# A change to a kernel

A Trainium2 kernel in raw Bass. Each change is traced through the code before it is run; then its result is given, and at the end why.

## The inputs

From the reference program:

~~~python
kernel_name = 'mk_prb_d2_jaxref_r4_0341c4'
~~~

The reference program's inputs, by name, type and shape:

~~~text
L0_attn_hidden_states: float32 [1, 4096, 256]
L0_attn_c_attn_w: float32 [256, 768]
L0_attn_c_attn_b: float32 [768]
L0_attn_c_proj_w: float32 [256, 256]
L0_attn_c_proj_b: float32 [256]
L0_ffn_kernel: bfloat16 [256, 256]
L0_ffn_input_scale: float32 [1]
L0_ffn_kernel_scale: float32 [1]
L0_ffn_bias: bfloat16 [256]
L1_attn_Wqkv: float32 [256, 768]
L1_attn_Wproj: float32 [256, 256]
L1_ffn_n1_w: float32 [256]
L1_ffn_n2_w: float32 [256]
L1_ffn_wq: float32 [256, 256]
L1_ffn_wk: float32 [256, 256]
L1_ffn_wv: float32 [256, 256]
L1_ffn_wo: float32 [256, 256]
L1_ffn_qn_w: float32 [16]
L1_ffn_kn_w: float32 [16]
L1_ffn_gate_w: float32 [4, 256]
L1_ffn_e0_up: float32 [512, 256]
L1_ffn_e0_down: float32 [256, 512]
L1_ffn_e1_w1: float32 [512, 256]
L1_ffn_e1_w2: float32 [512, 256]
L1_ffn_e1_down: float32 [256, 512]
L1_ffn_e2_l1: float32 [512, 256]
L1_ffn_e2_l2: float32 [512, 512]
L1_ffn_e2_l3: float32 [512, 512]
L1_ffn_e2_l4: float32 [256, 512]
L1_ffn_e3_down: float32 [256, 256]
L1_ffn_e3_up: float32 [512, 256]
L1_ffn_e3_out: float32 [256, 512]
~~~

## The kernel

This version passes the check below. Parts that the changes do not touch are left out, as marked.

~~~python
from contextlib import ExitStack
import numpy as np
import concourse.bass as bass
from concourse import mybir
F32 = mybir.dt.float32
BF16 = mybir.dt.bfloat16
F16 = mybir.dt.float16
U32 = mybir.dt.uint32
F32R = mybir.dt.float32r
ALU = mybir.AluOpType
ACT = mybir.ActivationFunctionType
AX = mybir.AxisListType
P = 128
TOKENS, DIM = 4096, 256
HEADS, HEAD_DIM = 16, 16
STRIP = 512
STRIPS = TOKENS // STRIP
BLOCKS = STRIP // P
DC = DIM // P
GROUP = 4
GROUPS = HEADS // GROUP
GCOL = 32
# ... lines 23 to 30 left out
NSTR = TOKENS // STRIDE
# ... lines 32 to 60 left out
def _build(nc, ctx, d, out):
# ... lines 62 to 99 left out
    with ExitStack() as st1:
# ... lines 101 to 177 left out
        def embed_pe():
# ... lines 179 to 189 left out
            for s in range(STRIPS):
                high_low = xt[s % 2]
                pe.wait_ge(xt_split, s + 1)
                for b in range(BLOCKS):
                    tok = slice(b * P, (b + 1) * P)
# ... lines 195 to 280 left out
        def embed_dve():
# ... lines 282 to 350 left out
            for s in range(STRIPS):
                vt = ves[s % 2]
                for half in range(2):
# ... lines 354 to 356 left out
                    for i in range(2):
                        b = 2 * half + i
                        dve.tensor_tensor(
                            vt[:, b, :].rearrange("p (h n) -> p h n", n=GCOL)[:, :, 0:HEAD_DIM],
# ... lines 361 to 377 left out
                    m.then_inc(part_low_set, 1)
                if s + 1 < STRIPS:
                    low(s + 1)
                for half in range(2):
                    y = ys[half]
                    dve.wait_ge(y_copied, 2 * s + half + 1)
                    chain.then(dve.tensor_tensor(y[:], y[:], bias8[:].unsqueeze(1).broadcast_to([P, 2, DIM]), ALU.add))
                    chain.settle()
                    dve.wait_ge(based, s + 1)
                    x_half = xs[s % 3][:, 2 * half:2 * half + 2, :]
                    dve.tensor_tensor(x_half, x_half, y[:], ALU.add).then_inc(summed, 1)
                if s + 1 < STRIPS:
                    quantise(s + 1)
        def embed_pool():
            pool.memset(ones[:], 1.0).then_inc(ones_filled, 1)
            for tile in ves:
                pool.memset(tile[:], 1.0).then_inc(ones_set, 1)
            def base(s):
                pool.wait_ge(normed, s + 1)
                x = xs[s % 3]
                for b in range(BLOCKS):
                    m = pool.tensor_tensor(x[:, b, :], x[:, b, :], bproj[:], ALU.add)
                m.then_inc(based, 1)
            pool.wait_ge(weights_in, 7 * 16)
            base(0)
            for s in range(STRIPS):
                if s + 1 < STRIPS:
                    base(s + 1)
        embed_sp()
        embed_pe()
        embed_act()
        embed_dve()
        embed_pool()
        stage_end([(gemm8_done, 2 * STRIPS), (y_copied, 2 * STRIPS), (summed, 2 * STRIPS), (part_low_set, 2 * STRIPS), (ones_stored, 16),
                   (v_stored[0], 64 * 4), (v_stored[1], 64 * 4), (parts_stored, 32 * STRIPS),
                   (base_stored[0], 16 * 3), (base_stored[1], 16 * 3), (base_stored[2], 16 * 2)])
    queries_in, ao_stored = [sem(f"queries_in{i}") for i in range(8)], [sem(f"aos_stored{i}") for i in range(2)]
    pv_copied, negated = sem("pv_copied"), sem("negated")
    def attend(jobs, stage, splits, past):
        sparse = jobs == (0,)
        held = 4 if sparse else 8
        groups = [(a, g) for a in jobs for g in range(GROUPS)]
        units = [(a, g, j if n % 2 == 0 else STRIPS - 1 - j) for n, (a, g) in enumerate(groups) for j in range(STRIPS)]
        sizes = [NSTR // P + 1 if sparse else BLOCKS * (j + 1) for _, _, j in units]
        ends = list(np.cumsum(sizes).tolist())
        total = ends[-1]
        def tiles_of(n):
            j = units[n][2]
            if sparse:
                return [("strided", 2 * i + odd, b) for i in range(PAIRS) for b in range(BLOCKS) for odd in range(2)] + [
                    ("local", odd, b) for b in range(0, BLOCKS, 2) for odd in range(2)]
            return [(kc, 2 * i + odd, b) for kc in range(j + 1) for i in range(PAIRS) for b in range(BLOCKS) for odd in range(2)]
        def lead(n):
            if sparse:
                return sizes[0] + 2
            if n >= len(units) - STRIPS:
                return sizes[n] + 4
            return min(max(sizes) + 4, 10 + int((2 * BLOCKS * (ends[n] - sizes[n])) ** 0.5))
        order = []
        ahead = [(n, t) for n in range(len(units)) for t in tiles_of(n)]
        at = 0
        def emit_tiles(goal):
            nonlocal at
            while at < min(goal, len(ahead)):
                n, tile = ahead[at]
                first_tile = at == 0 or ahead[at - 1][0] != n
                if first_tile:
                    order.append(("queries", n + 1, None))
                order.append(("tile", n, tile))
                of_unit = at - 4 * (ends[n] - sizes[n])
                if of_unit == 5 and n >= 1:
                    order.append(("hand", n - 1, None))
                at += 1
                if at == 4 * ends[n]:
                    order.append(("negate", n, None))
                    if n == len(units) - 1:
                        order.append(("hand", n, None))
        for n in range(len(units)):
            emit_tiles(4 * (ends[n] - sizes[n] + lead(n)))
            emit_tiles(4 * ends[n] + 6)
# ... lines 458 to 473 stand in the diff
            if kind in ("tile", "hand", "out"):
                side_at[kind, n, what] = len(side_at)
        with ExitStack() as st:
            keys_in, values_in, str_in = ([sem(f"{k}_{stage}_in{i}") for i in range(2)] for k in ("keys", "values", "strided"))
            first_keys_in = sem(f"first_keys_{stage}_in")
            masks_in, bias_set = sem(f"masks_{stage}_in"), sem(f"after_bias_{stage}_set")
            side_filled, side_freed = sem(f"side_filled_{stage}"), sem(f"side_freed_{stage}")
            scored, exp_done, weighed = (sem(f"{k}_{stage}") for k in ("scored", "exp_done", "weighed"))
            split_done = sem(f"split_{stage}")
            compacted = sem("strided_keys_set") if sparse else None
            keys = [sbuf(st, f"keys_{stage}_{i}", [P, PAIRS, TOKENS], F32R) for i in range(2)]
            values = [sbuf(st, f"values_{stage}_{i}", [P, TOKENS // P, GROUP * GCOL]) for i in range(2)]
            queries = [sbuf(st, f"queries_{stage}_{i}", [P, PAIRS, STRIP], F32R) for i in range(held)]
            probs = [sbuf(st, f"probs_{stage}_{i}", [P, 2, STRIP]) for i in range(6)]
            maxes = [sbuf(st, f"maxes_{stage}_{i}", [P, GROUP * BLOCKS, STRIPS]) for i in range(2)]
            neg = sbuf(st, f"neg_{stage}", [P, GROUP * BLOCKS])
            neg_parts = [sbuf(st, f"neg_parts_{stage}_{i}", [P, 2, MROWS, PAIRS, BLOCKS], F32R) for i in range(2)]
            neg_rows = [sbuf(st, f"neg_rows_{stage}_{i}", [MROWS * GROUP * BLOCKS, P], F32R) for i in range(2)]
            outs = [sbuf(st, f"outs_{stage}_{i}", [P, STRIP]) for i in range(2)]
            recips = [sbuf(st, f"recips_{stage}_{i}", [P, BLOCKS, GROUP]) for i in range(2)]
            aos = [sbuf(st, f"aos_{stage}_{i}", [P, BLOCKS, GROUP * HEAD_DIM]) for i in range(2)]
            masks = []
            masked_scores = [sbuf(st, f"masked_scores_{stage}_{i}", [P, STRIP]) for i in range(2)]
            if not sparse:
                causal_add = sbuf(st, "causal_add", [P, STRIP], BF16)
                eye2 = sbuf(st, "eye2_bf", [P, 2, P], BF16)
                tri_key2 = sbuf(st, "tri_key2", [P, 2, P], BF16)
                halves = [(eye2, "c_ident_bf"), (tri_key2, "c_tri_key")]
            if sparse:
                after_add = sbuf(st, "after_add", [P, 2 * NSTR - P // STRIDE], F16)
                str_keys = [sbuf(st, f"str_keys_{i}", [P, PAIRS, NSTR], F32R) for i in range(2)]
                str_values = [sbuf(st, f"str_values_{i}", [P, NSTR // P, GROUP * GCOL]) for i in range(2)]
                mask_q = sbuf(st, "mask_q", [P, P // STRIDE], F16)
                eye2 = sbuf(st, "eye2_h", [P, 2, P], F16)
                mask_k2 = sbuf(st, "mask_k2", [P, 2, 2 * P * STRIDE - STRIP], F16)
                after_bias = sbuf(st, "after_bias", [P, 1])
                tri0_q2 = sbuf(st, "tri0_q2", [P, 2, P], F16)
                tri0_k2 = sbuf(st, "tri0_k2", [P, 2, P], F16)
                masks = [(mask_q, "c_mask_q")]
                halves = [(eye2, "c_ident_h"), (mask_k2, "c_mask_k"), (tri0_q2, "c_tri0_q"), (tri0_k2, "c_tri0_k")]
            mask_loads = len(masks) + 2 * len(halves) + 4
            def load_keys(queue, group, tokens, loaded):
                a, g = groups[group]
                for odd in range(2):
                    for i, (_, part) in enumerate(TERMS):
                        src = parts_d[a][part][DIM + g * GROUP * HEAD_DIM:DIM + (g + 1) * GROUP * HEAD_DIM, tokens]
                        first_row = odd * HALF + i * HEAD_DIM
                        queue.dma_start(keys[group % 2][first_row:first_row + HEAD_DIM, :, tokens].bitcast(F32),
                                        src.rearrange("(h o e) t -> o e h t", o=2, e=HEAD_DIM)[odd]).then_inc(loaded, 16)
            def load_values(queue, group):
                a, g = groups[group]
                queue.dma_start(values[group % 2][:], v_d[a][g].rearrange("(b p) n -> p b n", p=P)).then_inc(values_in[group % 2], 16)
                if sparse:
                    queue.dma_start(str_values[group % 2][:], v_d[a][g].rearrange("(c p e) n -> p c e n", p=P, e=STRIDE)
                                    [:, :, STRIDE - 1, :]).then_inc(str_in[group % 2], 16)
            def attend_sp():
                def load_queries(n):
                    a, g, j = units[n]
                    if n >= held:
                        sp.wait_ge(weighed, ends[n - held])
                    for odd in range(2):
                        for i, (part, _) in enumerate(TERMS):
                            src = parts_d[a][part][g * GROUP * HEAD_DIM:(g + 1) * GROUP * HEAD_DIM, j * STRIP:(j + 1) * STRIP]
                            first_row = odd * HALF + i * HEAD_DIM
                            sp.dma_start(queries[n % held][first_row:first_row + HEAD_DIM, :, :].bitcast(F32),
                                         src.rearrange("(h o e) t -> o e h t", o=2, e=HEAD_DIM)[odd]).then_inc(queries_in[n % 8], 16)
                def load_split(i):
                    tiles, loaded, chunks = splits
                    src, high, _ = chunks[i]
                    if i >= 2:
                        sp.wait_ge(split_done, i - 1)
                    sp.dma_start(tiles[i % 2][:, 0:high.shape[1]], src).then_inc(loaded[i % 2], 16)
                for tile, name in masks:
                    sp.dma_start(tile[:], d[name]).then_inc(masks_in, 16)
                for tile, name in halves:
                    for odd in range(2):
                        sp.dma_start(tile[odd * HALF:(odd + 1) * HALF, :, :], d[name][:, 0:tile.shape[2]].rearrange("(a r) n -> r a n", r=HALF)).then_inc(masks_in, 16)
                for tile in keys:
                    for odd in range(2):
                        first_row = odd * HALF + TROWS
                        sp.dma_start(tile[first_row:first_row + MROWS, :, :].bitcast(F32), ones_d).then_inc(masks_in, 16)
                if sparse:
                    load_keys(sp, 0, slice(0, TOKENS), first_keys_in)
                    load_queries(0)
                else:
                    load_keys(sp, 0, slice(0, STRIP), first_keys_in)
                    load_queries(0)
                for kind, n, what in order:
# ... lines 562 to 565 left out
                    elif kind == "hand":
                        sp.wait_ge(side_freed, side_at[kind, n, what] + 1)
# ... lines 568 to 571 left out
                    elif kind == "out":
                        a, g, j = units[n]
                        sp.wait_ge(side_freed, side_at[kind, n, what] + 1)
                        cols = slice(g * GROUP * HEAD_DIM, (g + 1) * GROUP * HEAD_DIM)
                        sp.dma_start(rows_of(ao_d[a], j)[:, :, cols], aos[n % 2][:]).then_inc(ao_stored[n % 2], 16)
            def wait_keys(n):
                group = n // STRIPS
                if group == 0:
                    pe.wait_ge(first_keys_in, 96)
                    if not sparse and n >= 1:
                        pe.wait_ge(keys_in[0], 96)
                else:
                    pe.wait_ge(keys_in[group % 2], 96 * (group // 2 + (1 if group % 2 or not sparse else 0)))
            def attend_pe():
                def rows(h, n):
                    return slice(h % 2 * HALF, h % 2 * HALF + n)
                def add_masks(banks, mask, start, stop):
                    for part in range(2):
                        for odd, bank in banks:
                            own = slice(odd * HALF, (odd + 1) * HALF)
# ... lines 592 to 595 left out
                    return m
                pe.wait_ge(masks_in, 16 * mask_loads)
                for kind, n, what in order:
                    if kind not in ("tile", "hand", "out", "unit", "score", "weigh"):
                        continue
                    a, g, j = units[n]
                    k, q = keys[n // STRIPS % 2], queries[n % held]
                    v = values[n // STRIPS % 2]
                    if kind in ("tile", "hand", "out"):
                        e = side_at[kind, n, what]
                        bank = psum[:, 5 + e % 3, :]
                        if e >= 3:
                            pe.wait_ge(side_freed, e - 2)
                    if kind == "tile":
                        kc, h, b = what
                        if what == tiles_of(n)[0]:
                            pe.wait_ge(queries_in[n % 8], 128 * ((past + n) // 8) + 96)
                            wait_keys(n)
                            if sparse:
                                pe.wait_ge(compacted, 2 * (n // STRIPS + 1))
                        if kc == "strided":
                            m = pe.matmul(bank, q[rows(h, TROWS), h // 2, b * P:(b + 1) * P], str_keys[n // STRIPS % 2][rows(h, TROWS), h // 2, :],
                                          start=True, stop=True)
                        elif kc == "local":
                            add_masks([(h, bank)], tri0_q2, True, False)
                            for i in range(PAIRS):
                                for block in (b, b + 1):
                                    own, col = j * STRIP + block * P, (2 * i + block - b) * P
                                    m = pe.matmul(bank[:, col:col + P], q[rows(h, TROWS), i, block * P:(block + 1) * P],
                                                  k[rows(h, TROWS), i, own:own + P], start=False, stop=(i == PAIRS - 1 and block > b))
                        else:
                            width = (b + 1) * P if kc == j else STRIP
                            m = pe.matmul(bank[:, 0:width], q[rows(h, TROWS), h // 2, b * P:(b + 1) * P],
                                          k[rows(h, TROWS), h // 2, kc * STRIP:kc * STRIP + width], start=True, stop=True)
                        m.then_inc(side_filled, 1)
                    elif kind == "hand":
                        pe.wait_ge(negated, past + n + 1)
                        pe.transpose(bank[0:MROWS * GROUP * BLOCKS, 0:P], neg_parts[n % 2][:].bitcast(F32).rearrange("p o s h b -> p (o s h b)"),
                                     ident[:]).then_inc(side_filled, 1)
                    elif kind == "out":
                        pe.wait_ge(pv_copied, past + n + 1)
                        for b in range(BLOCKS):
                            m = pe.transpose(bank[:, b * P:(b + 1) * P], outs[n % 2][:, b * P:(b + 1) * P], ident[:])
                        m.then_inc(side_filled, 1)
                    elif kind == "unit":
                        pe.wait_ge(queries_in[n % 8], 128 * ((past + n) // 8 + 1))
                    elif kind == "score":
                        m_at, c, h = what
                        i = 2 * m_at + h // 2
                        at2 = 2 * (i % 2)
                        if h % 2 == 0 and i >= 2:
                            pe.wait_ge(exp_done, i - 1)
                        if h % 2 == 0:
                            continue
                        pair = [psum[:, at2, :], psum[:, at2 + 1, :]]
                        if not sparse:
                            diagonal = c >= BLOCKS * j
                            first_col = max(0, c - BLOCKS * j) * P
                            for odd in range(2):
                                own, full = rows(odd, SROWS), pair[odd]
                                m = pe.matmul(full[:, first_col:STRIP], k[own, h // 2, c * P:(c + 1) * P], q[own, h // 2, first_col:STRIP],
                                              start=True, stop=not diagonal)
                            if diagonal:
                                m = add_masks([(odd, full[:, first_col:first_col + P]) for odd, full in enumerate(pair)], tri_key2, False, True)
                        elif c < NSTR // P:
                            before = j * STRIP - c * P * STRIDE
                            partly = -STRIP < before < P * STRIDE
                            for odd in range(2):
                                own, full = rows(odd, SROWS), pair[odd]
                                m = pe.matmul(full, str_keys[n // STRIPS % 2][own, h // 2, c * P:(c + 1) * P], q[own, h // 2, :],
                                              start=True, stop=not partly)
                            if partly:
                                m = add_masks(list(enumerate(pair)), mask_k2[:, :, before:before + STRIP], False, True)
                        else:
                            add_masks(list(enumerate(pair)), tri0_k2, True, False)
                            for b in range(BLOCKS):
                                at = j * STRIP + b * P
                                for odd, full in enumerate(pair):
                                    own = rows(odd, SROWS)
                                    m = pe.matmul(full[:, b * P:(b + 1) * P], k[own, h // 2, at:at + P], q[own, h // 2, b * P:(b + 1) * P],
# ... lines 676 to 683 stand in the diff
                            if n >= 1:
# ... lines 685 to 703 stand in the diff
                        act.wait_ge(first_keys_in, 96)
                        act.wait_ge(masks_in, 16 * mask_loads)
                    else:
                        act.wait_ge(keys_in[group % 2], 96 * (group // 2 + group % 2))
                    if group >= 2:
                        act.wait_ge(weighed, ends[STRIPS * (group - 1) - 1])
                    for odd in range(2):
                        own = slice(odd * HALF, odd * HALF + SROWS)
                        act.activation(str_keys[group % 2][own, :, :], keys[group % 2][own, :, STRIDE - 1::STRIDE].bitcast(F32),
                                       ACT.Copy).then_inc(compacted, 1)
                if sparse:
                    compact(0)
                    act.wait_ge(bias_set, 1)
                for n, (a, g, j) in enumerate(units):
                    if sparse and n % STRIPS == STRIPS - 3 and n // STRIPS + 1 < len(groups):
                        compact(n // STRIPS + 1)
                    for c in range(sizes[n]):
                        m_at = ends[n] - sizes[n] + c
                        first_col = 0 if sparse else max(0, c - BLOCKS * j) * P
                        hidden = sparse and c < NSTR // P and j * STRIP - c * P * STRIDE <= -STRIP
                        extra = {"bias": after_bias[:, 0:1]} if hidden else {}
                        for half in range(2):
                            i = 2 * m_at + half
                            at2 = 2 * (i % 2)
                            act.wait_ge(scored, i + 1)
                            if i >= 6 and half == 0:
                                act.wait_ge(weighed, m_at - 2)
                            act.activation(probs[i % 6][:, :, first_col:STRIP], psum[:, at2:at2 + 2, first_col:STRIP],
                                           ACT.Exp, scale=SCALE, **extra).then_inc(exp_done, 1)
                    act.wait_ge(weighed, ends[n])
                    if n >= 2:
                        act.wait_ge(side_filled, side_at["out", n - 2, None] + 1)
                    act.activation(outs[n % 2][:], psum[:, 4, :], ACT.Copy).then_inc(pv_copied, 1)
            def attend_dve():
                if sparse:
                    dve.memset(after_bias[:], NEG0 * SCALE).then_inc(bias_set, 1)
                    chain.then(dve.memset(after_add[:, 0:NSTR - P // STRIDE], 0.0))
                    chain.then(dve.memset(after_add[:, NSTR:], NEG0))
                    dve.wait_ge(masks_in, 16 * mask_loads)
                    chain.then(dve.tensor_copy(after_add[:, NSTR - P // STRIDE:NSTR], mask_q[:]))
                else:
                    chain.then(dve.memset(causal_add[:], 0.0))
                    chain.settle()
                    chain.then(dve.tensor_copy(causal_add[:, STRIP - P:STRIP], tri_query[:]))
                chain.settle()
                for kind, n, what in order:
                    if kind == "tile":
                        kc, h, b = what
                        a, g, j = units[n]
                        e = side_at[kind, n, what]
                        bank, mx = psum[:, 5 + e % 3, :], maxes[n % 2]
                        dve.wait_ge(side_filled, e + 1)
                        if kc in ("strided", j):
                            width, mask = STRIP, None
                            if kc == "strided":
                                first = (STRIPS * BLOCKS - 1 - BLOCKS * j - b) * P // STRIDE
                                mask = after_add[:, first:first + NSTR]
                            else:
                                width = (b + 1) * P
                                mask = causal_add[:, STRIP - width:STRIP]
                            if e >= 2:
                                dve.wait_ge(side_freed, e - 1)
                            m = dve.tensor_tensor_reduce(out=masked_scores[e % 2][:, 0:width], in0=bank[:, 0:width], in1=mask, scale=1.0, scalar=-3e38,
                                                         op0=ALU.add, op1=ALU.max,
                                                         accum_out=mx[:, h * BLOCKS + b, 0:1] if sparse else mx[:, h * BLOCKS + b, kc:kc + 1])
                        elif kc == "local":
                            m = dve.tensor_reduce(mx[:].rearrange("p (h o b) s -> p o h b s", o=2, b=BLOCKS)[:, h, :, b:b + 2, 1],
                                                  bank.rearrange("p (h b n) -> p h b n", h=PAIRS, b=2), AX.X, ALU.max)
                        else:
                            m = dve.tensor_reduce(mx[:, h * BLOCKS + b, kc:kc + 1], bank, AX.X, ALU.max)
                        m.then_inc(side_freed, 1)
                    elif kind == "negate":
                        a, g, j = units[n]
                        mx, n3 = maxes[n % 2], neg_parts[n % 2]
                        dve.wait_ge(side_freed, side_at["tile", n, tiles_of(n)[-1]] + 1)
                        if n >= 2:
                            dve.wait_ge(side_filled, side_at["hand", n - 2, None] + 1)
                        high = n3[:, :, 0].rearrange("p o h b -> p h o b")
                        low = n3[:, :, 1].rearrange("p o h b -> p h o b")
                        negs = neg[:].rearrange("p (h o b) -> p h o b", o=2, b=BLOCKS)
                        chain.then(dve.tensor_reduce(neg[:], mx[:, :, 0:2 if sparse else j + 1], AX.X, ALU.max, negate=True))
# ... lines 785 to 788 left out
                    elif kind == "hand":
                        e = side_at[kind, n, what]
# ... lines 791 to 794 left out
                    elif kind == "out":
                        e = side_at[kind, n, what]
# ... lines 797 to 805 left out
            def attend_pool():
                tiles, loaded, chunks = splits
                def load(group):
                    if group == 1:
                        pool.wait_ge(weighed, ends[0])
                    else:
                        pool.wait_ge(weighed, ends[STRIPS * (group - 1) - 1])
                    load_keys(pool, group, slice(0, TOKENS), keys_in[group % 2])
                    load_values(pool, group)
                if not sparse:
                    load_keys(pool, 0, slice(STRIP, TOKENS), keys_in[0])
# ... lines 817 to 831 left out
            stage_end([(side_freed, len(side_at)), (side_filled, len(side_at)), (weighed, total), (pv_copied, past + len(units)),
# ... lines 833 to 836 left out
    attend((0,), "sparse", (stage3, [sem(f"stage3_in{i}") for i in range(2)], [
# ... lines 838 to 840 left out
    with middle_early, ExitStack() as st3:
# ... lines 842 to 882 left out
        parts_order.append((STRIPS - 1, 2))
# ... lines 884 to 897 left out
        for s in range(STRIPS):
            if s + 1 < STRIPS:
                root_order += [("ln", s + 1), ("rms", s + 1)]
            if s >= 1:
                root_order.append(("heads", s - 1))
        root_order.append(("heads", STRIPS - 1))
# ... lines 904 to 948 left out
        def middle_pe():
# ... lines 950 to 984 left out
            def project(s, a, weight):
                xt = xts[a - 1]
                pe.wait_ge(x_split, 2 * s + a)
                for b in range(BLOCKS):
                    tok = slice(b * P, (b + 1) * P)
# ... lines 990 to 1109 left out
        def middle_dve():
# ... lines 1111 to 1191 left out
            def make_lows(s, a):
# ... lines 1193 to 1196 left out
                for half in range(2):
                    dve.wait_ge(part_high_set, 2 * k + half + 1)
                    fs = slice(2 * half, 2 * half + 2)
# ... lines 1200 to 1280 left out
    with ExitStack() as st5:
# ... lines 1282 to 1308 left out
        for name, n_in, n_out, first_col in (
                ("e0_down", HID, DIM, MASKED), ("e2_l2", HID, HID, 0), ("e1_down", HID, DIM, MASKED), ("e3_down", DIM, DIM, 0),
                ("e2_l3", HID, HID, 0), ("e3_up", DIM, HID, 0), ("e2_l4", HID, DIM, MASKED), ("e3_out", HID, DIM, MASKED)):
            late_chunks += matrix(st5, name, d["L1_ffn_" + name], n_in, n_out, first_col)
# ... lines 1313 to 1318 left out
        for name, _, _, n_out, _, gate in layers:
            first_h.append(first_h[-1] + n_out * (2 if gate else 1))
            first_g.append(first_g[-1] + n_out)
# ... lines 1322 to 1326 left out
        for s in range(STRIPS):
# ... lines 1328 to 1331 left out
            if s + 1 < STRIPS:
                o_order.append(("router", s + 1, 0))
# ... lines 1334 to 1718 left out
~~~

## The check

Each version is built for the chip and then run in the instruction-level simulator with its race detector on. The run must end, and the outputs must be finite and agree with the reference within bounds. A version can fail by a data race, a semaphore race, a deadlock, NaN or inf, wrong values, a read of memory that it has not written, or a refusal by the build. The simulator fills memory that was never written with NaN and refuses most reads of bytes that still belong to an earlier tile.

## Change 1, to the kernel above

~~~diff
--- before.py
+++ after.py
@@ -458,16 +458,16 @@
             order.append(("unit", n, None))
             for c in range(sizes[n]):
                 m = ends[n] - sizes[n] + c
-                emit_tiles(4 * (m + lead(n)) + 2)
                 for h in range(GROUP):
                     order.append(("score", n, (m, c, h)))
-                    if n >= 1 and c == 1 and h == 3:
-                        order.append(("out", n - 1, None))
-                    if h % 2 == 1:
-                        emit_tiles(4 * (m + lead(n)) + (2, 4)[h // 2])
-                if c >= 1:
-                    order.append(("weigh", n, (m - 1, c - 1)))
-            order.append(("weigh", n, (m, c)))
+                if n >= 1 and c == 1:
+                    order.append(("out", n - 1, None))
+                for half in range(2):
+                    emit_tiles(4 * (m + lead(n)) + 2 * half + 2)
+                    if c >= 1:
+                        order.append(("weigh", n, (m - 1, c - 1, half)))
+            order.append(("weigh", n, (m, c, 0)))
+            order.append(("weigh", n, (m, c, 1)))
         order.append(("out", len(units) - 1, None))
         side_at = {}
         for kind, n, what in order:
@@ -676,8 +676,8 @@
                                                   start=False, stop=(b == BLOCKS - 1))
                         m.then_inc(scored, 1)
                     else:
-                        m_at, c = what
-                        if c == 0:
+                        m_at, c, half = what
+                        if c == 0 and half == 0:
                             pe.wait_ge(values_in[n // STRIPS % 2], 16 * (n // STRIPS // 2 + 1))
                             if sparse:
                                 pe.wait_ge(str_in[n // STRIPS % 2], 16 * (n // STRIPS // 2 + 1))
@@ -685,19 +685,24 @@
                                 pe.wait_ge(pv_copied, past + n)
                         pe.wait_ge(exp_done, 2 * m_at + 2)
                         local = sparse and c == NSTR // P
-                        for b in (range(BLOCKS) if local else (None,)):
+                        first_col = max(half * STRIP // 2, 0 if sparse else (c - BLOCKS * j) * P)
+                        last_col = (half + 1) * STRIP // 2
+                        if first_col >= last_col:
+                            continue
+                        for b in (range(first_col // P, last_col // P) if local else (None,)):
                             for h in range(GROUP):
                                 own_rows = slice(h * GCOL, (h + 1) * GCOL)
                                 if local:
                                     cols, vt = slice(b * P, (b + 1) * P), v[:, BLOCKS * j + b, own_rows]
                                 elif sparse:
-                                    cols, vt = slice(0, STRIP), str_values[n // STRIPS % 2][:, c, own_rows]
+                                    cols, vt = slice(first_col, last_col), str_values[n // STRIPS % 2][:, c, own_rows]
                                 else:
-                                    cols, vt = slice(max(0, c - BLOCKS * j) * P, STRIP), v[:, c, own_rows]
+                                    cols, vt = slice(first_col, last_col), v[:, c, own_rows]
                                 m = pe.matmul(psum[own_rows, 4, cols], vt, probs[(2 * m_at + h // 2) % 6][:, h % 2, cols],
                                               start=(c == 0), stop=(c == sizes[n] - 1 and b in (None, BLOCKS - 1)),
                                               skip_group_check=True)
-                        m.then_inc(weighed, 1)
+                        if half == 1:
+                            m.then_inc(weighed, 1)
             def attend_act():
                 def compact(group):
                     if group == 0:
~~~

### Trace

1. The hunks, in order.
 - Hunk 1 (`order` building): the tile emission that came before the scores and between them moves after all four `score` entries. `out` for n-1 follows the scores of c == 1. Each `weigh` entry becomes two, with a `half` of 0 or 1. It touches the positions in `order` and so `side_at`, banks 5 to 7, `side_filled` and `side_freed`.
 - Hunk 2 (`attend_pe`, weigh): unpacks `m_at, c, half`; the waits on `values_in`, `str_in` and `pv_copied` run only for c == 0 and half == 0.
 - Hunk 3: column range per half, `continue` on an empty range, local blocks split 0-1 and 2-3, and `weighed` raised only at half 1. It touches PSUM bank 4, `probs`, `weighed`, and the `start`/`stop` flags.

2. Hunk 1, emission goals. For a given c the old goals were 4(m+lead)+2 twice over, then +4. The new ones are +2 for half 0 and +4 for half 1. The last goal per c is unchanged, so every tile is still emitted. The tiles of unit n, with hand n, still come before `unit` n through `emit_tiles(4 * ends[n] + 6)`. For a middle unit that goal reaches `of_unit` 5 of unit n+1, where `("hand", n, None)` is appended; the last unit appends its own hand. The step closes on those two lines.

3. Do score, exp and weigh deadlock with tiles later in PE order? Score m with h = 2 has i = 2m+1 and waits `exp_done` 2m, meaning both exps of m-1. The first exp of m-1 waits `weighed` at (m-1)-2 = m-3. PE has already issued weigh m-2 during the previous trip, so `weighed` can reach m-1. For m = 3, score waits `exp_done` 6, whose exps need at most `weighed` 0. Tiles wait `side_freed` e-2, which DVE raises in the same side order. No tile moves ahead of something it needs; closed by `act.wait_ge(weighed, m_at - 2)`.

4. `out` n-1 waits `pv_copied` past+n. ACT makes that copy after `weighed` ends[n-1], and both halves of the final weigh of n-1 precede unit n in `order`. So the wait can be met. `weigh` c = 0 of unit n comes after that `out` and waits the same `pv_copied` value before overwriting bank 4. Both ends of the c loop agree, since every unit has at least two chunks: causal sizes are at least 4, and sparse has the strided chunks plus one.

5. Hunk 2: can half 0 of c = 0 be skipped, losing its waits? The waits stand above the `continue`. For c == 0 the causal term is (0 - 4j)·128, at most 0, so the range is 0:256 in any case. Half 1 follows in the same PE stream. The value and `pv_copied` waits therefore cover both.

6. Hunk 3, `weighed`. Causal, j = 0, sizes 4, half 0: c = 0 gives 0:256, c = 1 gives 128:256, c = 2 and c = 3 give 256:256 and 384:256, both skipped. Half 1: 256:512, 256:512, 256:512, 384:512. Half 1 is never empty, so `m` is defined and `weighed` rises once per c. The Trainium skill's TensorE page says matmuls start and complete in program order, so the increment on half 1's last matmul also covers half 0. The total stays `total`, and reuse of `probs` stays guarded.

7. Operands. The moving slice is 256 or 128 columns of `probs`, the output is the same columns of bank 4 on 32 partitions, and the stationary slice is unchanged. Local b is 0-1 then 2-3, with columns inside the half. `probs` columns below the causal first column are not written by the exp and not read here, since `first_col` takes the maximum of both bounds. No unwritten read arises. `stop` for half 0 is absent at the causal end, but already before the change the last causal chunk reached only columns 384:512, and `skip_group_check=True` stands on the call; the PSUM page also says `last_mm` has no observable effect.

8. `start=(c == 0)`. Does it still open exactly one accumulation per quadrant? Take h = 0, rows 0:32, bank 4. Previously c == 0 issued one matmul for this quadrant over 0:512 with `start=True`. Now half 0 issues one with `start=True` over 0:256, and half 1 issues another with `start=True` over 256:512 in the same bank and quadrant. The Trainium skill's PSUM page says a `first_mm` matmul clears the written bits over the whole 2 KiB bank of each quadrant it writes, whichever columns it writes, and leaves the data. It also warns that two groups open in one bank and quadrant cannot both use it.

9. Following bits for sparse unit 0. After c = 0 half 0, bits of columns 0:256 are set and hold chunk 0's sum. After c = 0 half 1, bits 0:256 are clear and 256:512 are set. At c = 1 half 0, `start` is False, the bits of 0:256 are clear, so the matmul overwrites chunk 0's contribution and sets the bits. If c = 1 is the local chunk, its b = 0 and b = 1 matmuls overwrite columns 0:128 and 128:256 the same way. Later chunks add. Columns 256:512 are right.

10. Is the clear perhaps avoided by h? Each h has its own quadrant, `own_rows = slice(h * GCOL, (h + 1) * GCOL)` with GCOL 32, so h does not interfere; but both halves of one h share a quadrant. For causal j = 1, sizes 8, columns 0:256 lose keys 0:128. For causal j = 0, columns 128:256 lose chunk 0 while 0:128 keep it, since no later chunk covers those.

11. Form of the damage. The ones in `ves` beside the head columns point to the denominator being another row of the same matmul, so numerator and denominator both lose the first chunk. The ratio remains a softmax over fewer keys, with the query's own local or diagonal chunk kept. Every retained element was written, so no NaN fill is read. A zero denominator would need all remaining exps to underflow against a maximum in the lost chunk, which nothing printed suggests. The lines finishing DVE's `out` branch are left out.

12. Ranking. Ordering, counters and operand ranges hold. The second `start=True` in bank 4 erases the written bits of the first half on every unit and every schedule, so half the queries lose the first key chunk in both attention stages. For the first causal strips and in the sparse stage that is a sizable share of keys. The run is forecast to end with finite but wrong outputs.

Verdict before the run: it gives wrong values (chance of passing: 4 in 100).

### Result

The version produced NaN or inf.

~~~text
NonfiniteError: recips_dense_0 has 640 nonfinite elements, 1.953125%
~~~

## Trying a fix

Steps 8 and 9 found it: half 1's `start=(c == 0)` clears half 0's written bits, so c = 1 overwrites chunk 0. The 640 nonfinite elements of `recips_dense_0` are likely reciprocals of sums left at zero once the remaining exps underflow, which step 11 discounted.

~~~diff
--- before.py
+++ after.py
@@ -700,5 +700,5 @@
                                     cols, vt = slice(first_col, last_col), v[:, c, own_rows]
                                 m = pe.matmul(psum[own_rows, 4, cols], vt, probs[(2 * m_at + h // 2) % 6][:, h % 2, cols],
-                                              start=(c == 0), stop=(c == sizes[n] - 1 and b in (None, BLOCKS - 1)),
+                                              start=(c == 0 and half == 0), stop=(c == sizes[n] - 1 and b in (None, BLOCKS - 1)),
                                               skip_group_check=True)
                         if half == 1:
~~~

Each quadrant of bank 4 now gets one `start=True` per unit, at half 0 of c = 0. It clears the bits of all 512 columns, so half 1 overwrites 256:512 while 0:256 keep their bits, and later chunks add to both. Counts, waits and space do not change. The remaining risk is a second fault hidden in the `out` branch or in the reordered entries; no printed line points to one. Chance of passing: 91 in 100.

The patched version passed the check.

The pass confirms that one `start=True` per quadrant and unit in bank 4 removes the fault. The patch cures it and adds no wait; both halves and the skipped ranges stay. It does not prove that the nonfinite values came from underflow: that link was inferred, since the lines that finish DVE's `out` branch are left out. The patched version was not run on a chip.

## Why change 1 failed

The deciding rule is in the Trainium skill's PSUM page: a matmul with `start=True` clears the written bits of the whole bank in the quadrants it writes and keeps the data outside its own output. Before the change one matmul per quadrant covered columns 0:512 at c == 0, so nothing of the same group lay there to be cleared. A chip would lose the same sums by that page's measured rule; the failing version was not run on one.

The trace in hindsight. Steps 8 and 9 reached the fault. Step 11 went wrong: "A zero denominator would need all remaining exps to underflow against a maximum in the lost chunk, which nothing printed suggests." It assumed mild scores. The printed code shows the possibility: `mx[:, :, 0:2 if sparse else j + 1]` with `negate=True` takes the maximum over all chunks, chunk 0 included, while the ones set in `ves`, which point to the denominator, are summed over retained chunks only. Where the maximum lies in the lost chunk, nothing then keeps a term near 1 in that sum, and `recips` is named for the reciprocal. For j = 0, columns 128:256 keep only keys of their own diagonal block, so few terms remain.

How sharp the scores are is not printed, so the choice between wrong values and a nonfinite result could not be settled firmly, but the nonfinite result deserved weight. Step 11's "The ratio remains a softmax over fewer keys" fails wherever the denominator is zero, and step 12's "finite but wrong outputs", with the verdict of wrong values, was false.

Step 12's "half the queries" is slightly broad: in the causal stage, columns 0:128 of strip 0 keep chunk 0, as step 10 itself found.

To carry over. When a first accumulating matmul is split by columns within one bank and quadrant, check that no later piece carries `start` while an earlier piece still has terms to add. If the lost terms belong to a softmax whose maximum still counts them, a zero denominator is possible as well as wrong values.
